# A change to a kernel

A Trainium2 kernel in raw Bass. Each change is traced through the code before it is run; then its result is given, and at the end why.

## The inputs

From the reference program:

~~~python
kernel_name = 'mk_xattn_seq_d2_seqx_r4_93c8c7'
~~~

The reference program's inputs, by name, type and shape:

~~~text
x: float32 [4, 512, 320]
ctx_768: float32 [4, 1601, 192]
L0_xattn_n1_g: float32 [320]
L0_xattn_n1_b: float32 [320]
L0_xattn_q1: float32 [320, 320]
L0_xattn_k1: float32 [320, 320]
L0_xattn_v1: float32 [320, 320]
L0_xattn_o1_w: float32 [320, 320]
L0_xattn_o1_b: float32 [320]
L0_xattn_n2_g: float32 [320]
L0_xattn_n2_b: float32 [320]
L0_xattn_q2: float32 [320, 320]
L0_xattn_k2: float32 [192, 320]
L0_xattn_v2: float32 [192, 320]
L0_xattn_o2_w: float32 [320, 320]
L0_xattn_o2_b: float32 [320]
L0_xattn_n3_g: float32 [320]
L0_xattn_n3_b: float32 [320]
L0_xattn_ff_w1: float32 [320, 2560]
L0_xattn_ff_b1: float32 [2560]
L0_xattn_ff_w2: float32 [1280, 320]
L0_xattn_ff_b2: float32 [320]
L1_xattn_n1_g: float32 [320]
L1_xattn_n1_b: float32 [320]
L1_xattn_q1: float32 [320, 320]
L1_xattn_k1: float32 [320, 320]
L1_xattn_v1: float32 [320, 320]
L1_xattn_o1_w: float32 [320, 320]
L1_xattn_o1_b: float32 [320]
L1_xattn_n2_g: float32 [320]
L1_xattn_n2_b: float32 [320]
L1_xattn_q2: float32 [320, 320]
L1_xattn_k2: float32 [192, 320]
L1_xattn_v2: float32 [192, 320]
L1_xattn_o2_w: float32 [320, 320]
L1_xattn_o2_b: float32 [320]
L1_xattn_n3_g: float32 [320]
L1_xattn_n3_b: float32 [320]
L1_xattn_ff_w1: float32 [320, 2560]
L1_xattn_ff_b1: float32 [2560]
L1_xattn_ff_w2: float32 [1280, 320]
L1_xattn_ff_b2: float32 [320]
~~~

## The kernel

This version passes the check below. Parts that the changes do not touch are left out, as marked.

~~~python
from contextlib import ExitStack
import concourse.bass as bass
from concourse import mybir
F32 = mybir.dt.float32
F32R = mybir.dt.float32r
ALU = mybir.AluOpType
ACT = mybir.ActivationFunctionType
AX_X = mybir.AxisListType.X
P = 128
B, T, D = 4, 512, 320
L = 2
J, C = 1601, 192
H, DH = 20, 16
F = 4 * D
EPS = 1e-5
HG = 4
G = H // HG
TT = T // P
KC = 3
DC = [(c * P, min(P, D - c * P)) for c in range(KC)]
CC = C // 2
JP = J + 1
JT = (J + P - 1) // P
JN = [(n, min(512, JP - n)) for n in range(0, JP, 512)]
FM = F // P
RING = 3
DRING = 4
QK_RING = 3
class Attn:
    def __init__(self, keys, key_rows, units, unit_at, stage, slot0, kt0, num0):
        self.keys = keys
        self.kt = len(key_rows)
        self.key_rows = key_rows
        self.units = units
        self.unit_at = unit_at
        self.mt_at = self.kt - 1
        self.stage = stage
        self.slots = 4 * self.kt + 2
        self.slot0, self.kt0, self.num0 = slot0, kt0, num0
    def turn_slot(self, g):
        if isinstance(g, int):
            return self.slot0 + (0 if g == 0 else g * self.slots - 1)
        return g * self.slots + (self.slot0 - 1)
    def bank_at(self, g):
        return g * (4 + 2 * len(self.units)) + (POS[self.stage] + 2 * len(self.units))
def spread(n, kt, first, last):
    at = [0] * kt
    for i in range(n):
        at[first + i * (last - first + 1) // n] += 1
    return at
HALF = 802
SELF_UNITS = [(h, (q, q + 1), 0, T) for h in range(HG) for q in range(0, TT, 2)]
CROSS_UNITS = [(h, (q,), n, min(HALF, JP - n)) for h in range(HG) for q in range(TT) for n in (0, HALF)]
SELF = Attn(T, [P] * TT, SELF_UNITS, spread(len(SELF_UNITS), TT, 1, 3), "max1", 0, 0, 0)
CROSS = Attn(JP, [min(P, J - k * P) for k in range(JT)], CROSS_UNITS, spread(len(CROSS_UNITS), JT, 2, 11),
             "max2", G * SELF.slots, G * SELF.kt, G)
SLOTS = G * (SELF.slots + CROSS.slots)
KTS = G * (SELF.kt + CROSS.kt)
GROUPS = 2 * G
KT_CREDIT = 2 + TT
assert SELF.slots % RING == 0 and CROSS.slots % RING == 0 and SELF.kt0 % 2 == 0 and CROSS.kt0 % 2 == 0
STAGES = [("t1", KC, 1, 0), ("q1", KC, 1, 0), ("k1", KC, 1, 0), ("v1", TT, 1, 3),
# ... lines 63 to 66 left out
POS, COUNT, WIDTH, SKIP = {}, {}, {}, {}
BANKS = 0
for _name, _n, _w, _skip in STAGES:
    POS[_name], COUNT[_name], WIDTH[_name], SKIP[_name] = BANKS, _n, _w, _skip
    BANKS += _n * _w + _skip
assert BANKS % DRING == 0 and all(POS[s] % DRING == 0 for s in ("max1", "max2", "ff1"))
def done(stage, i=None):
    return POS[stage] + (COUNT[stage] if i is None else i + 1) * WIDTH[stage]
def begin(stage, i):
    return POS[stage] + (i + 1) * WIDTH[stage]
def step(stage, i):
    return WIDTH[stage] + (SKIP[stage] if i == COUNT[stage] - 1 else 0)
KEY_JOBS = [(c, n, cols) for n, cols in JN for c in range(KC)]
ROW_JOBS = [(c, 0, T) for c in range(KC)]
QK0 = {"q1": 0, "k1": KC, "q2": 2 * KC, "k2": 3 * KC}
QK_TILES = 3 * KC + len(KEY_JOBS)
assert QK_TILES % QK_RING == 0
STACK = {"q": (0, 1, 0), "k": (0, 0, 1)}
K_ROWS = 3 * DH
Q_ROWS = 64
STAGE_DMAS = 4
STORE_DMAS = 3
SMALL = ["q1", "k1", "v1", "q2"]
def blocks_kernel(nc, x, ctx_in, w, out):
    es = ExitStack()
    with es:
        def sb(name, shape, dt=F32):
            return es.enter_context(nc.sbuf_tensor(name, shape, dt))
        def sem(name):
            return es.enter_context(nc.semaphore(name))
# ... lines 97 to 101 left out
        brow = sb("brow", [P, 3, D])
        gcol = sb("gcol", [P, 3, 2, KC])
        b1col = sb("b1col", [P, 2, FM])
        X = sb("X", [P, TT, D])
        HN = sb("HN", [P, TT, D])
        hT = sb("hT", [P, KC, T])
        stats = sb("stats", [P, TT, 6])
        mv = sb("mv", [P, TT, 2])
        rstd = sb("rstd", [P, 2, TT])
        CT = sb("CT", [P, JT, C])
        cT_OA = sb("cT_OA", [P, 2 * JP])
        cT = cT_OA[0:CC, :].rearrange("p (c n) -> p c n", c=2)
        OA = cT_OA[:, 0:(G + 1) * T].rearrange("p (g n) -> p g n", g=G + 1)
        V_uT = sb("V_uT", [P, FM * T])
        V = V_uT[:, 0:JT * D].rearrange("p (k n) -> p k n", k=JT)
        uT = V_uT[:, :].rearrange("p (m n) -> p m n", m=FM)
        KS = sb("KS", [P, 2, 2, JP], F32R)
        QS = sb("QS", [P, 2, HG, T], F32R)
        VS = sb("VS", [P, 2, JT, HG, 32])
        ET = sb("ET", [P, 2, HG, T])
        QK = ET[:, :, :, :].rearrange("p a h n -> p (a h) n")
        OU = sb("OU", [P, T])
        RD = sb("RD", [P, TT, HG])
        mx = sb("mx", [P, TT, HG, 2])
        nm = sb("nm", [P, TT, HG])
        MS = sb("MS", [P, TT, 2, 2, 2])
        MT = sb("MT", [2 * HG, T])
# ... lines 129 to 131 left out
        pd = [es.enter_context(nc.psum_tensor(f"pd{i}", [P, 2, 512], F32)) for i in range(DRING // 2)]
        pr = [es.enter_context(nc.psum_tensor(f"pr{i}", [P, 512], F32)) for i in range(RING)]
        po = es.enter_context(nc.psum_tensor("po", [P, 512], F32))
        def bank(pos):
            return pd[(pos % DRING) // 2][:, pos % 2, :]
        def split_tile(q, part, rows, cols):
            return QK[0:rows, 2 * (q % QK_RING) + part, 0:cols]
        scr = {k: nc.dram_tensor("scr_" + k, (H, Q_ROWS if k[0] == "q" else K_ROWS, JP if k == "k2" else T), F32,
# ... lines 140 to 145 left out
        x_in = sem("x_in")
        ctx_loaded = sem("ctx_loaded")
        wff1_in = [sem(f"wff1_in{i}") for i in range(2)]
        bank_ready = sem("bank_ready")
        bank_free = sem("bank_free")
        slot_ready = sem("slot_ready")
        slot_free = sem("slot_free")
        high_ready = sem("high_ready")
        stored = [sem(f"stored{i}") for i in range(QK_RING)]
        stats_done = sem("stats_done")
# ... lines 156 to 159 left out
        bias_done = sem("bias_done")
        staged = sem("staged")
        vals_staged = sem("vals_staged")
        keys_done = sem("keys_done")
# ... lines 164 to 167 left out
        x_stored = sem("x_stored")
        passed = sem("passed")
        block = es.enter_context(nc.Block())
        def alone(eng):
            eng.sem_inc(passed, 1)
        def pairs(eng, group):
            with eng.Fori(0, G // 2) as i:
                group(i * 2, 0)
                group(i * 2 + 1, 1)
            group(G - 1, 0)
        W_LOADS = 4 * KC + 2 * HG + 2 + 3 + 6 * KC + 2
# ... lines 179 to 181 left out
        CONSTS = 6
        @block.sync
        def _(sp):
            sp.dma_start(out.rearrange("b (s p) d -> (b s) (p d)", p=32),
                         x.rearrange("b (s p) d -> (b s) (p d)", p=32)).then_inc(x_copied, 16)
            for s in stored:
                sp.sem_inc(s, 16 * STORE_DMAS)
            sp.sem_inc(max_in, 32)
            sp.wait_ge(x_copied, 16)
            sp.wait_ge(consts, CONSTS)
            ones = CT[0:2, :, :].rearrange("p t c -> p (t c)")[:, 0:JP]
            for par in range(2):
                for pair in range(2):
                    for e in (0, 64):
                        sp.dma_start(KS[e + 3 * DH:e + 3 * DH + 2, par, pair, :].bitcast(F32), ones
                                     ).then_inc(ones_in, 16)
            sp.wait_ge(zeroed, len(cleared))
            for k in ("q1", "q2"):
                for h in (0, H // 2):
                    sp.dma_start(scr[k][h:h + H // 2, K_ROWS:Q_ROWS, :].rearrange("h r n -> r h n"),
                                 V_uT[0:Q_ROWS - K_ROWS, :].rearrange("p (h n) -> p h n", h=H // 2)
                                 ).then_inc(ones_in, 16)
            sp.wait_ge(ones_in, 16 * 12)
            with sp.Fori(0, L) as l:
                def load(dst, src):
                    sp.dma_start(dst, src).then_inc(w_in, 16)
                def layer(name):
                    a = w[name]
                    return a[bass.ds(l, 1)].rearrange(
                        "l " + " ".join("abc"[:len(a.shape) - 1]) + " -> (l a) " + " ".join("bc"[:len(a.shape) - 2]))
# ... lines 212 to 229 left out
                with sp.Fori(0, B) as b:
                    it = l * B + b
                    entry = out[bass.ds(b, 1)].rearrange("b (t p) d -> p (b t) d", p=P)
                    sp.dma_start(X[:, :, :], entry).then_inc(x_in, 16)
                    full = (JT - 1) * P
                    sp.dma_start(CT[:, 0:JT - 1, :], ctx_in[bass.ds(b, 1), 0:full, :].rearrange(
                        "b (t p) c -> p (b t) c", p=P)).then_inc(ctx_loaded, 16)
                    sp.dma_start(CT[0:J - full, JT - 1, :], ctx_in[bass.ds(b, 1), full:J, :].rearrange(
                        "b p c -> (b p) c")).then_inc(ctx_loaded, 16)
                    def store(kind, jobs):
                        for i, (c, n0, cols) in enumerate(jobs):
                            q, (r, m) = QK0[kind] + i, DC[c]
                            sp.wait_ge(bank_free, it * BANKS + DRING + done(kind, i))
                            for k, part in enumerate(STACK[kind[0]]):
                                sp.dma_start(scr[kind][r // DH:(r + m) // DH, k * DH:(k + 1) * DH, n0:n0 + cols],
                                             split_tile(q, part, m, cols)).then_inc(stored[q % QK_RING], 16)
                    def wait_stored(tiles):
                        for s in range(QK_RING):
                            n = (tiles - s + QK_RING - 1) // QK_RING
                            sp.wait_ge(stored[s], it * (16 * STORE_DMAS * QK_TILES // QK_RING) + 16 * STORE_DMAS * (1 + n))
                            alone(sp)
                    def attention(a, qs, ks):
                        def group(g, par):
                            sp.wait_ge(keys_done, it * KTS + g * a.kt + (KT_CREDIT + a.kt0 - a.kt))
                            for e in range(2):
                                sp.dma_start(KS[64 * e:64 * e + K_ROWS, par, :, 0:a.keys].bitcast(F32),
                                             ks[bass.ds(g * HG + e, HG // 2, 2), :, :].rearrange("h r n -> r h n")
                                             ).then_inc(staged, 16)
                                sp.dma_start(QS[64 * e:64 * e + Q_ROWS, par, e::2, :].bitcast(F32),
                                             qs[bass.ds(g * HG + e, HG // 2, 2), :, :].rearrange("h r n -> r h n")
                                             ).then_inc(staged, 16)
                            sp.wait_ge(slot_free, it * SLOTS + RING + 1 + a.turn_slot(g))
                            for e in range(2):
                                r = 64 * e + K_ROWS
                                sp.dma_start(QS[r:r + 2, par, e::2, :].bitcast(F32), MT[4 * e:4 * e + 4, :]
                                             ).then_inc(max_in, 16)
                        group(0, 0)
                        with sp.Fori(0, G // 2) as i:
                            group(i * 2 + 1, 1)
                            group(i * 2 + 2, 0)
# ... lines 270 to 273 left out
                    store("q2", ROW_JOBS)
                    store("k2", KEY_JOBS)
                    wait_stored(QK_TILES)
                    attention(CROSS, scr["q2"], scr["k2"])
                    with sp.Fori(0, FM // 2) as i:
                        for a in range(2):
                            m = i * 2 + a
                            sp.wait_ge(bank_ready, it * BANKS + m * 2 + (POS["ff1"] - 2))
                            for v in range(2):
                                for c, (r, rows) in enumerate(DC):
                                    sp.dma_start(wff1[0:rows, a, c, v, :],
                                                 w["ff_w1"][bass.ds(l, 1), r:r + rows, bass.ds(m * P + v * F, P)
                                                            ].rearrange("l p n -> (l p) n")).then_inc(wff1_in[a], 16)
                    sp.wait_ge(bank_free, it * BANKS + DRING + BANKS)
                    sp.dma_start(entry, X[:, :, :]).then_inc(x_stored, 16)
                    sp.wait_ge(x_stored, it * 16 + 16)
                    alone(sp)
        @block.gpsimd
        def _(pool):
            gp = nc.gpsimd
            for t in cleared:
                gp.memset(t, 0.0).then_inc(zeroed, 1)
            pool.sem_inc(vals_staged, 1)
            gp.memset(minus_half[:, :], -0.5).then_inc(consts, 1)
            gp.memset(OU[:, :], 1.0).then_inc(consts, 1)
            gp.memset(CT[:, :, :], 1.0).then_inc(consts, 1)
            pool.wait_ge(zeroed, len(cleared))
            gp.affine_select(out=ident[:, :], in_=ident[:, :], compare_op=ALU.not_equal, fill=1.0,
                             base=0, pattern=[[-1, P]], channel_multiplier=1).then_inc(consts, 1)
            of_head = sel[:, :].rearrange("p (a m) -> p a m", a=HG)
            gp.affine_select(out=of_head, in_=of_head, compare_op=ALU.not_equal, fill=1.0,
                             base=-DH, pattern=[[-32, HG], [0, 32]], channel_multiplier=1).then_inc(consts, 1)
            gp.memset(VS[:, :, :, :, DH:DH + 1], 1.0).then_inc(consts, 1)
            with pool.Fori(0, L) as l:
                pool.wait_ge(w_in, l * (16 * W_LOADS) + 16 * W_LOADS)
                alone(pool)
                with pool.Fori(0, B) as b:
                    it = l * B + b
                    def norm_scale(i):
                        pool.wait_ge(mean_done, it * (3 * TT) + TT * (i + 1))
                        alone(pool)
                        gp.tensor_scalar(rstd[:, 0, :], mv[:, :, 1], EPS, None, ALU.add).then_inc(var_done, 1)
                        pool.wait_ge(var_done, it * 3 + i + 1)
                        gp.tensor_tensor(rstd[:, 1, :], rstd[:, 0, :], minus_half[:, :], ALU.pow
                                         ).then_inc(rstd_done, 1)
                        pool.wait_ge(norm_done, it * (3 * TT) + TT * (i + 1))
                        for t in range(TT):
                            gp.tensor_tensor(X[:, t, :], X[:, t, :], brow[:, i, :], ALU.add).then_inc(bias_done, 1)
                    def attention(a, stage):
                        def stage_values(g, par):
                            pool.wait_ge(keys_done, it * KTS + g * a.kt + (KT_CREDIT + a.kt0 - a.kt))
                            alone(pool)
                            for k in range(0, a.kt, 4):
                                n = min(4, a.kt - k)
                                ins = gp.tensor_copy(VS[:, par, k:k + n, :, 0:DH],
                                                     V[:, k:k + n, bass.ds(g * (HG * DH), HG * DH)].rearrange(
                                                         "p k (h d) -> p k h d", h=HG))
                            ins.then_inc(vals_staged, 1)
                        pool.wait_ge(bank_free, it * BANKS + DRING + done(stage))
                        alone(pool)
                        pairs(pool, stage_values)
                    norm_scale(0)
                    attention(SELF, "v1")
                    norm_scale(1)
                    attention(CROSS, "v2")
                    norm_scale(2)
        @block.scalar
        def _(act):
            act.sem_inc(slot_free, RING)
            act.sem_inc(sums_out, 1)
            with act.Fori(0, L) as l:
                act.wait_ge(w_in, l * (16 * W_LOADS) + 16 * W_LOADS)
                with act.Fori(0, B) as b:
                    it = l * B + b
                    def high(kind, jobs, scale):
                        for i, (c, n0, cols) in enumerate(jobs):
                            q, m = QK0[kind] + i, DC[c][1]
                            act.wait_ge(bank_ready, it * BANKS + done(kind, i))
                            act.wait_ge(stored[q % QK_RING], it * (16 * STORE_DMAS * QK_TILES // QK_RING) + 16 * STORE_DMAS * (1 + q // QK_RING))
                            nc.scalar.activation(split_tile(q, 0, m, cols).bitcast(F32R),
                                                 bank(POS[kind] + i)[0:m, 0:cols], ACT.Copy, scale=scale
                                                 ).then_inc(high_ready, 1)
                    def attention(a):
                        def turn(g, r, slot, skip=0):
                            act.wait_ge(max_in, it * (32 * GROUPS) + g * 32 + 32 * (a.num0 + 1))
                            act.wait_ge(slot_ready, it * SLOTS + slot + 1)
                            nc.scalar.copy(MT[:, :], pr[r % RING][0:2 * HG, :]).then_inc(slot_free, 1 + skip)
                        def group(g, par, last=False):
                            r, slot = 1, g * a.slots + (a.slot0 + 1)
                            for k, m in enumerate(a.key_rows):
                                act.wait_ge(keys_done, it * KTS + g * a.kt + (a.kt0 + k + KT_CREDIT - 1))
                                for h in range(HG):
                                    act.wait_ge(slot_ready, it * SLOTS + slot + 1)
                                    skip = last and k == a.kt - 1 and h == HG - 1
                                    nc.scalar.activation(ET[0:m, (par * a.kt + k) % 2, h, :], pr[r % RING][0:m, :],
                                                         ACT.Exp).then_inc(slot_free, 2 if skip else 1)
                                    r, slot = r + 1, slot + 1
                                if k == a.mt_at and not last:
                                    turn(g + 1, r, slot, skip=1)
                            act.wait_ge(keys_done, it * KTS + g * a.kt + (a.kt0 + a.kt + KT_CREDIT))
                            act.wait_ge(bank_free, it * BANKS + (a.bank_at(g) + 4 + DRING))
                            nc.scalar.copy(OU[:, :], po[:, :]).then_inc(sums_out, 1)
                        turn(0, 0, a.slot0)
                        with act.Fori(0, G // 2) as i:
                            group(i * 2, 0)
                            group(i * 2 + 1, 1)
                        group(G - 1, 0, last=True)
                    high("q1", ROW_JOBS, DH ** -0.5)
                    high("k1", ROW_JOBS, 1.0)
                    attention(SELF)
                    high("q2", ROW_JOBS, DH ** -0.5)
                    high("k2", KEY_JOBS, 1.0)
                    attention(CROSS)
                    with act.Fori(0, FM // 2) as i:
                        for j in range(2):
                            m = i * 2 + j
                            act.wait_ge(bank_ready, it * BANKS + m * 2 + (POS["ff1"] + 1))
                            act.wait_ge(bank_free, it * BANKS + m * 2 + (POS["ff1"] + DRING - 2))
                            nc.scalar.activation(ET[:, 0, j, :], bank(2 * j), ACT.Gelu,
                                                 bias=b1col[:, 1, bass.ds(m, 1)]).then_inc(gate_done, 1)
        @block.vector
        def _(dve):
            v = nc.vector
            dve.sem_inc(bank_free, DRING)
            with dve.Fori(0, L) as l:
                dve.wait_ge(w_in, l * (16 * W_LOADS) + 16 * W_LOADS)
                alone(dve)
                with dve.Fori(0, B) as b:
                    it = l * B + b
                    def normalise(i):
                        for t in range(TT):
                            v.bn_stats(stats[:, t, :], X[:, t, :]).then_inc(stats_done, 1)
                        for t in range(TT):
                            dve.wait_ge(stats_done, it * (3 * TT) + TT * i + t + 1)
                            alone(dve)
                            v.bn_aggr(mv[:, t, :], stats[:, t, :]).then_inc(mean_done, 1)
                        dve.wait_ge(rstd_done, it * 3 + i + 1)
                        for t in range(TT):
                            v.tensor_scalar(HN[:, t, :], X[:, t, :], mv[:, t, 0:1], rstd[:, 1, t:t + 1],
                                            ALU.subtract, ALU.mult).then_inc(norm_done, 1)
                        stage = f"t{i + 1}"
                        for c, (r, m) in enumerate(DC):
                            dve.wait_ge(bank_ready, it * BANKS + done(stage, c))
                            v.tensor_scalar(hT[0:m, c, :], bank(POS[stage] + c)[0:m, :], gcol[0:m, i, 0, c:c + 1],
                                            gcol[0:m, i, 1, c:c + 1], ALU.mult, ALU.add
                                            ).then_inc(bank_free, step(stage, c))
                    def low(kind, jobs, scale):
                        for i, (c, n0, cols) in enumerate(jobs):
                            q, m = QK0[kind] + i, DC[c][1]
                            dve.wait_ge(high_ready, it * QK_TILES + q + 1)
                            v.scalar_tensor_tensor(split_tile(q, 1, m, cols), bank(POS[kind] + i)[0:m, 0:cols],
                                                   scale, split_tile(q, 0, m, cols), ALU.mult, ALU.subtract
                                                   ).then_inc(bank_free, step(kind, i))
                    def take_values(stage, rows, groups):
                        dve.wait_ge(vals_staged, it * GROUPS + groups + 1)
                        for k, m in enumerate(rows):
                            dve.wait_ge(bank_ready, it * BANKS + done(stage, k))
                            v.tensor_copy(V[0:m, k, :], bank(POS[stage] + k)[0:m, 0:D]
                                          ).then_inc(bank_free, step(stage, k))
                    def attention(a):
                        def maxima(g, at):
                            for u, (h, qts, n0, cols) in enumerate(a.units):
                                dve.wait_ge(bank_ready, it * BANKS + at + (2 * u + 2))
                                both = pd[u % 2]
                                if a is SELF:
                                    v.reduce_max(mx[:, qts[0]:qts[0] + 2, h, 0], both[:, :, 0:cols], AX_X
                                                 ).then_inc(bank_free, 2)
                                else:
                                    v.reduce_max(mx[:, qts[0], h, n0 // HALF:n0 // HALF + 1],
                                                 both[:, :, :].rearrange("p a n -> p (a n)")[:, 0:cols], AX_X
                                                 ).then_inc(bank_free, 2)
                            dve.wait_ge(bank_free, it * BANKS + at + (2 * len(a.units) + DRING))
                            by_parity = nm[:, :, :].rearrange("p t (b e) -> p t e b", e=2)
                            v.tensor_reduce(nm[:, :, :], mx[:, :, :, 0:1 if a is SELF else 2], AX_X, ALU.max,
                                            negate=True).then_inc(max_steps, 1)
                            dve.wait_ge(max_steps, it * (3 * GROUPS) + g * 3 + (3 * a.num0 + 1))
                            v.tensor_copy(MS[:, :, :, 0, :].bitcast(F32R), by_parity).then_inc(max_steps, 1)
                            dve.wait_ge(max_steps, it * (3 * GROUPS) + g * 3 + (3 * a.num0 + 2))
                            v.tensor_tensor(MS[:, :, :, 1, :], by_parity, MS[:, :, :, 0, :], ALU.subtract
                                            ).then_inc(max_steps, 1)
                        def divide(g, at):
                            dve.wait_ge(bank_ready, it * BANKS + at + 2)
                            v.reciprocal(RD[:, :, :].rearrange("p t h -> p (t h)"), pd[0][:, 0, 0:TT * HG]
                                         ).then_inc(bank_free, 2)
                            dve.wait_ge(bank_ready, it * BANKS + at + 4)
                            dst = OA[:, G, :] if g is G else OA[:, bass.ds(g, 1), :].rearrange("p g n -> p (g n)")
                            v.tensor_tensor(dst, pd[1][:, 0, :], OU[:, :], ALU.mult).then_inc(bank_free, 2)
                        maxima(0, POS[a.stage])
                        with dve.Fori(0, G - 1) as i:
                            divide(i, a.bank_at(i))
                            maxima(i + 1, a.bank_at(i) + 4)
                        divide(G - 1, a.bank_at(G - 1))
                        divide(G, a.bank_at(G - 1) + 4)
                    def add_to_x(stage, biases):
                        for t in range(TT):
                            dve.wait_ge(bias_done, it * (3 * TT) + TT * biases + t + 1)
                            dve.wait_ge(bank_ready, it * BANKS + done(stage, t))
                            v.tensor_tensor(X[:, t, :], bank(POS[stage] + t)[:, 0:D], X[:, t, :], ALU.add
                                            ).then_inc(bank_free, step(stage, t))
                        dve.wait_ge(bank_free, it * BANKS + DRING + done(stage))
                        alone(dve)
# ... lines 475 to 483 left out
                    for c in range(2):
                        for i, (n0, cols) in enumerate(JN):
                            j = c * len(JN) + i
                            dve.wait_ge(bank_ready, it * BANKS + done("tc", j))
                            if n0 + cols > J:
                                v.tensor_copy(cT[:, c, J:JP], bank(POS["tc"] + j)[0:CC, J - 1 - n0:J - n0])
# ... lines 490 to 497 left out
                    with dve.Fori(0, FM // 2) as i:
                        for j in range(2):
# ... lines 500 to 502 left out
                            v.scalar_tensor_tensor(uT[:, bass.ds(m, 1), :].rearrange("p m n -> p (m n)"),
                                                   bank(2 * j + 1), b1col[:, 0, bass.ds(m, 1)], ET[:, 0, j, :],
                                                   ALU.add, ALU.mult).then_inc(bank_free, 2)
                    add_to_x("ff2", 2)
        @block.tensor
        def _(pe):
            mm = nc.tensor.matmul
            pe.sem_inc(keys_done, KT_CREDIT)
            pe.wait_ge(zeroed, len(cleared))
            pe.wait_ge(consts, CONSTS)
            pe.wait_ge(ones_in, 16 * 12)
            with pe.Fori(0, L) as l:
                pe.wait_ge(w_in, l * (16 * W_LOADS) + 16 * W_LOADS)
                alone(pe)
                with pe.Fori(0, B) as b:
                    it = l * B + b
                    def turn_norm(i):
                        stage = f"t{i + 1}"
                        for c, (r, m) in enumerate(DC):
                            pe.wait_ge(bank_free, it * BANKS + begin(stage, c))
                            alone(pe)
                            for t in range(TT):
                                if c == 0:
                                    pe.wait_ge(norm_done, it * (3 * TT) + TT * i + t + 1)
                                ins = nc.tensor.transpose(bank(POS[stage] + c)[0:m, t * P:(t + 1) * P],
                                                          HN[:, t, r:r + m], ident[:, :])
                            ins.then_inc(bank_ready, step(stage, c))
                    def project(kind):
                        for c, (r, m) in enumerate(DC):
                            pe.wait_ge(bank_free, it * BANKS + begin(kind, c))
                            for k in range(KC):
                                ins = mm(bank(POS[kind] + c)[0:m, :], wsq[kind][:, k, r:r + m], hT[:, k, :],
                                         start=k == 0, stop=k == KC - 1)
                            ins.then_inc(bank_ready, step(kind, c))
                    def attention(a):
                        def unit(par, u, at):
                            h, qts, n0, cols = a.units[u]
                            pe.wait_ge(bank_free, it * BANKS + at + (2 * u + 2))
                            if a is SELF:
                                parts = [(q, j, 0, cols) for j, q in enumerate(qts)]
                            else:
                                parts = [(qts[0], 0, n0, 512), (qts[0], 1, n0 + 512, cols - 512)]
                            for q, j, n, width in parts:
                                ins = mm(pd[u % 2][:, j, 0:width], QS[:, par, h, q * P:(q + 1) * P],
                                         KS[:, par, h // 2, n:n + width], start=True, stop=True)
                            ins.then_inc(bank_ready, 2)
                        def turn_max(g, r, slot, skip=0):
                            pe.wait_ge(slot_free, it * SLOTS + slot + 1)
                            pe.wait_ge(max_steps, it * (3 * GROUPS) + g * 3 + 3 * (a.num0 + 1))
                            for q in range(TT):
                                ins = mm(pr[r % RING][0:2 * HG, q * P:(q + 1) * P],
                                         MS[:, q, :, :, :].rearrange("p e a b -> p (e a b)"), ident[:, :],
                                         start=True, stop=True)
                            ins.then_inc(slot_ready, 1 + skip)
                        def weigh(g, par, k):
                            m = a.key_rows[k]
                            for h in range(HG):
                                n = 4 * (k + 1)
                                if h == 0:
                                    pe.wait_ge(slot_free, it * SLOTS + g * a.slots + (a.slot0 + 1 + n + RING))
                                ins = mm(po[32 * h:32 * h + 32, :], VS[0:m, par, k, h, :],
                                         ET[0:m, (par * a.kt + k) % 2, h, :], start=k == 0, stop=k == a.kt - 1)
                            ins.then_inc(keys_done, 1)
                        def turn_divisors(g, at):
                            pe.wait_ge(sums_out, it * GROUPS + g + (a.num0 + 1))
                            pe.wait_ge(bank_free, it * BANKS + at + 2)
                            for q in range(TT):
                                ins = mm(pd[0][:, 0, q * HG:(q + 1) * HG], OU[:, q * P:(q + 1) * P], sel[:, ::32],
                                         start=True, stop=True)
                            ins.then_inc(bank_ready, 2)
                        def spread_reciprocals(at):
                            pe.wait_ge(bank_free, it * BANKS + at + (DRING + 2))
                            for q in range(TT):
                                for h in range(HG):
                                    ins = mm(pd[1][32 * h:32 * h + 32, 0, q * P:(q + 1) * P],
                                             RD[:, q, h:h + 1].to_broadcast([P, 32]), ident[:, :],
                                             start=True, stop=True)
                            ins.then_inc(bank_ready, 2)
                        def group(g, par, last=False):
                            r, slot, u = 1, g * a.slots + (a.slot0 + 1), 0
                            at = a.bank_at(g)
                            if not last:
                                nxt = g + 1
                            pe.wait_ge(max_in, it * (32 * GROUPS) + g * 32 + 32 * (a.num0 + 2))
                            for k, m in enumerate(a.key_rows):
                                for h in range(HG):
                                    pe.wait_ge(slot_free, it * SLOTS + slot + 1)
                                    skip = last and k == a.kt - 1 and h == HG - 1
                                    mm(pr[r % RING][0:m, :], KS[:, par, h // 2, k * P:k * P + m], QS[:, par, h, :],
                                       start=True, stop=True).then_inc(slot_ready, 2 if skip else 1)
                                    r, slot = r + 1, slot + 1
                                    if k == 0 and h == 2:
                                        turn_divisors(g, at)
                                if k == 1:
                                    spread_reciprocals(at)
                                if not last:
                                    if u == 0 and a.unit_at[k]:
                                        pe.wait_ge(staged, it * (16 * STAGE_DMAS * GROUPS) + nxt * (16 * STAGE_DMAS)
                                                   + 16 * STAGE_DMAS * (a.num0 + 1))
                                    for _ in range(a.unit_at[k]):
                                        unit(1 - par, u, at + 4)
                                        u += 1
                                if k == 1:
                                    pe.wait_ge(vals_staged, it * GROUPS + g + (a.num0 + 2))
                                if k:
                                    weigh(g, par, k - 1)
                                if k == a.mt_at and not last:
                                    turn_max(nxt, r, slot, skip=1)
                            weigh(g, par, a.kt - 1)
                            if last:
                                turn_divisors(G, at + 4)
                                spread_reciprocals(at + 4)
                        pe.wait_ge(staged, it * (16 * STAGE_DMAS * GROUPS) + 16 * STAGE_DMAS * (a.num0 + 1))
                        for u in range(len(a.units)):
                            unit(0, u, POS[a.stage])
# ... lines 618 to 622 left out
                    def project_out(kind):
                        pe.wait_ge(bank_free, it * BANKS + (DRING + POS[kind]))
                        for t in range(TT):
                            pe.wait_ge(bank_free, it * BANKS + begin(kind, t))
                            for g in range(G):
                                ins = mm(bank(POS[kind] + t)[:, 0:D], OA[:, g + 1, t * P:(t + 1) * P], wo[kind][:, g, :],
                                         start=g == 0, stop=g == G - 1)
                            ins.then_inc(bank_ready, step(kind, t))
                    turn_norm(0)
                    pe.wait_ge(bank_free, it * BANKS + (DRING + done("t1")))
                    project("q1")
                    project("k1")
                    for t in range(TT):
                        pe.wait_ge(bank_free, it * BANKS + begin("v1", t))
                        for k in range(KC):
                            ins = mm(bank(POS["v1"] + t)[:, 0:D], hT[:, k, t * P:(t + 1) * P], wsq["v1"][:, k, :],
                                     start=k == 0, stop=k == KC - 1)
                        ins.then_inc(bank_ready, step("v1", t))
                    attention(SELF)
                    project_out("o1")
# ... lines 643 to 691 left out
_W = ["n1_g", "n1_b", "q1", "k1", "v1", "o1_w", "o1_b", "n2_g", "n2_b", "q2", "k2", "v2", "o2_w", "o2_b",
      "n3_g", "n3_b", "ff_w1", "ff_b1", "ff_w2", "ff_b2"]
def kernel(**inputs):
# ... lines 695 to 703 left out
    aps = {name: nc.dram_tensor(name, a.shape, mybir.dt.from_np(a.dtype), kind="ExternalInput").ap()
           for name, a in arrays.items()}
    out = nc.dram_tensor("out_dram", (B, T, D), F32, kind="ExternalOutput").ap()
# ... lines 707 to 709 left out
~~~

## The check

Each version is built for the chip and then run in the instruction-level simulator with its race detector on. The run must end, and the outputs must be finite and agree with the reference within bounds. A version can fail by a data race, a semaphore race, a deadlock, NaN or inf, wrong values, a read of memory that it has not written, or a refusal by the build. The simulator fills memory that was never written with NaN and refuses most reads of bytes that still belong to an earlier tile. The race detector takes semaphore waits and drains, with what follows from them, as order. Queue order serves between TensorE's matmuls and transposes, except in the row-tile case below; on another engine it does not order a compute instruction's write after an earlier compute instruction's read, whatever the distance. It also counts as data races, when nothing orders them, two engines on one PSUM bank and 32-partition quadrant, reads included; two matmuls from different row tiles of one tiling mode into one bank and quadrant; and two Pool instructions in which different Q7 cores both read or both write the same 16 partitions, the cores being counted from each operand's start partition. A wait on an engine's compute instruction covers its earlier compute instructions. Most reads of SBUF or PSUM bytes last written under another tensor's name are refused, padding included.

## Change 1, to the kernel above

~~~diff
--- before.py
+++ after.py
@@ -27,20 +27,20 @@
 DRING = 4
 QK_RING = 3
 class Attn:
-    def __init__(self, keys, key_rows, units, unit_at, stage, slot0, kt0, num0):
+    def __init__(self, keys, key_rows, units, unit_at, mt_at, stage, slot0, kt0, num0):
         self.keys = keys
         self.kt = len(key_rows)
         self.key_rows = key_rows
         self.units = units
         self.unit_at = unit_at
-        self.mt_at = self.kt - 1
+        self.mt_at = mt_at
         self.stage = stage
         self.slots = 4 * self.kt + 2
         self.slot0, self.kt0, self.num0 = slot0, kt0, num0
     def turn_slot(self, g):
-        if isinstance(g, int):
-            return self.slot0 + (0 if g == 0 else g * self.slots - 1)
-        return g * self.slots + (self.slot0 - 1)
+        if isinstance(g, int) and g == 0:
+            return self.slot0
+        return g * self.slots + (self.slot0 + 1 - self.slots + 4 * (self.mt_at + 1))
     def bank_at(self, g):
         return g * (4 + 2 * len(self.units)) + (POS[self.stage] + 2 * len(self.units))
 def spread(n, kt, first, last):
@@ -51,8 +51,8 @@
 HALF = 802
 SELF_UNITS = [(h, (q, q + 1), 0, T) for h in range(HG) for q in range(0, TT, 2)]
 CROSS_UNITS = [(h, (q,), n, min(HALF, JP - n)) for h in range(HG) for q in range(TT) for n in (0, HALF)]
-SELF = Attn(T, [P] * TT, SELF_UNITS, spread(len(SELF_UNITS), TT, 1, 3), "max1", 0, 0, 0)
-CROSS = Attn(JP, [min(P, J - k * P) for k in range(JT)], CROSS_UNITS, spread(len(CROSS_UNITS), JT, 2, 11),
+SELF = Attn(T, [P] * TT, SELF_UNITS, [2, 3, 3, 0], 2, "max1", 0, 0, 0)
+CROSS = Attn(JP, [min(P, J - k * P) for k in range(JT)], CROSS_UNITS, spread(len(CROSS_UNITS), JT, 1, 10), 11,
              "max2", G * SELF.slots, G * SELF.kt, G)
 SLOTS = G * (SELF.slots + CROSS.slots)
 KTS = G * (SELF.kt + CROSS.kt)
@@ -70,6 +70,7 @@
     POS[_name], COUNT[_name], WIDTH[_name], SKIP[_name] = BANKS, _n, _w, _skip
     BANKS += _n * _w + _skip
 assert BANKS % DRING == 0 and all(POS[s] % DRING == 0 for s in ("max1", "max2", "ff1"))
+UNIT_PLACES = {0: (), 1: (3,), 2: (1, 4), 3: (0, 2, 4), 4: (0, 1, 3, 4)}
 def done(stage, i=None):
     return POS[stage] + (COUNT[stage] if i is None else i + 1) * WIDTH[stage]
 def begin(stage, i):
@@ -103,6 +104,7 @@
         gcol = sb("gcol", [P, 3, 2, KC])
         b1col = sb("b1col", [P, 2, FM])
         X = sb("X", [P, TT, D])
+        XN = sb("XN", [P, TT, D])
         HN = sb("HN", [P, TT, D])
         hT = sb("hT", [P, KC, T])
         stats = sb("stats", [P, TT, 6])
@@ -187,6 +189,7 @@
             for s in stored:
                 sp.sem_inc(s, 16 * STORE_DMAS)
             sp.sem_inc(max_in, 32)
+            sp.sem_inc(x_stored, 16)
             sp.wait_ge(x_copied, 16)
             sp.wait_ge(consts, CONSTS)
             ones = CT[0:2, :, :].rearrange("p t c -> p (t c)")[:, 0:JP]
@@ -202,6 +205,15 @@
                                  V_uT[0:Q_ROWS - K_ROWS, :].rearrange("p (h n) -> p h n", h=H // 2)
                                  ).then_inc(ones_in, 16)
             sp.wait_ge(ones_in, 16 * 12)
+            def load_entry(b):
+                full = (JT - 1) * P
+                sp.dma_start(XN[:, :, :], out[bass.ds(b, 1)].rearrange("b (t p) d -> p (b t) d", p=P)
+                             ).then_inc(x_in, 16)
+                sp.dma_start(CT[:, 0:JT - 1, :], ctx_in[bass.ds(b, 1), 0:full, :].rearrange(
+                    "b (t p) c -> p (b t) c", p=P)).then_inc(ctx_loaded, 16)
+                sp.dma_start(CT[0:J - full, JT - 1, :], ctx_in[bass.ds(b, 1), full:J, :].rearrange(
+                    "b p c -> (b p) c")).then_inc(ctx_loaded, 16)
+            load_entry(0)
             with sp.Fori(0, L) as l:
                 def load(dst, src):
                     sp.dma_start(dst, src).then_inc(w_in, 16)
@@ -230,12 +242,6 @@
                 with sp.Fori(0, B) as b:
                     it = l * B + b
                     entry = out[bass.ds(b, 1)].rearrange("b (t p) d -> p (b t) d", p=P)
-                    sp.dma_start(X[:, :, :], entry).then_inc(x_in, 16)
-                    full = (JT - 1) * P
-                    sp.dma_start(CT[:, 0:JT - 1, :], ctx_in[bass.ds(b, 1), 0:full, :].rearrange(
-                        "b (t p) c -> p (b t) c", p=P)).then_inc(ctx_loaded, 16)
-                    sp.dma_start(CT[0:J - full, JT - 1, :], ctx_in[bass.ds(b, 1), full:J, :].rearrange(
-                        "b p c -> (b p) c")).then_inc(ctx_loaded, 16)
                     def store(kind, jobs):
                         for i, (c, n0, cols) in enumerate(jobs):
                             q, (r, m) = QK0[kind] + i, DC[c]
@@ -250,7 +256,8 @@
                             alone(sp)
                     def attention(a, qs, ks):
                         def group(g, par):
-                            sp.wait_ge(keys_done, it * KTS + g * a.kt + (KT_CREDIT + a.kt0 - a.kt))
+                            if not (isinstance(g, int) and g == 0):
+                                sp.wait_ge(slot_ready, it * SLOTS + g * a.slots + (a.slot0 - a.slots + 1))
                             for e in range(2):
                                 sp.dma_start(KS[64 * e:64 * e + K_ROWS, par, :, 0:a.keys].bitcast(F32),
                                              ks[bass.ds(g * HG + e, HG // 2, 2), :, :].rearrange("h r n -> r h n")
@@ -274,6 +281,11 @@
                     store("q2", ROW_JOBS)
                     store("k2", KEY_JOBS)
                     wait_stored(QK_TILES)
+                    sp.wait_ge(bias_done, it * (3 * TT) + TT)
+                    alone(sp)
+                    sp.wait_ge(bank_free, it * BANKS + DRING + done("tc"))
+                    alone(sp)
+                    load_entry((b + 1) % B)
                     attention(CROSS, scr["q2"], scr["k2"])
                     with sp.Fori(0, FM // 2) as i:
                         for a in range(2):
@@ -286,7 +298,7 @@
                                                             ].rearrange("l p n -> (l p) n")).then_inc(wff1_in[a], 16)
                     sp.wait_ge(bank_free, it * BANKS + DRING + BANKS)
                     sp.dma_start(entry, X[:, :, :]).then_inc(x_stored, 16)
-                    sp.wait_ge(x_stored, it * 16 + 16)
+                    sp.wait_ge(x_stored, it * 16 + 32)
                     alone(sp)
         @block.gpsimd
         def _(pool):
@@ -317,8 +329,11 @@
                         gp.tensor_tensor(rstd[:, 1, :], rstd[:, 0, :], minus_half[:, :], ALU.pow
                                          ).then_inc(rstd_done, 1)
                         pool.wait_ge(norm_done, it * (3 * TT) + TT * (i + 1))
+                        if i == 0:
+                            pool.wait_ge(x_stored, it * 16 + 16)
                         for t in range(TT):
-                            gp.tensor_tensor(X[:, t, :], X[:, t, :], brow[:, i, :], ALU.add).then_inc(bias_done, 1)
+                            gp.tensor_tensor(X[:, t, :], (X if i else XN)[:, t, :], brow[:, i, :], ALU.add
+                                             ).then_inc(bias_done, 1)
                     def attention(a, stage):
                         def stage_values(g, par):
                             pool.wait_ge(keys_done, it * KTS + g * a.kt + (KT_CREDIT + a.kt0 - a.kt))
@@ -354,22 +369,23 @@
                                                  bank(POS[kind] + i)[0:m, 0:cols], ACT.Copy, scale=scale
                                                  ).then_inc(high_ready, 1)
                     def attention(a):
-                        def turn(g, r, slot, skip=0):
+                        def turn(g, r, slot):
                             act.wait_ge(max_in, it * (32 * GROUPS) + g * 32 + 32 * (a.num0 + 1))
-                            act.wait_ge(slot_ready, it * SLOTS + slot + 1)
-                            nc.scalar.copy(MT[:, :], pr[r % RING][0:2 * HG, :]).then_inc(slot_free, 1 + skip)
+                            act.wait_ge(slot_ready, it * SLOTS + slot + 2)
+                            nc.scalar.copy(MT[:, :], pr[r % RING][0:2 * HG, :]).then_inc(slot_free, 1)
                         def group(g, par, last=False):
                             r, slot = 1, g * a.slots + (a.slot0 + 1)
                             for k, m in enumerate(a.key_rows):
                                 act.wait_ge(keys_done, it * KTS + g * a.kt + (a.kt0 + k + KT_CREDIT - 1))
                                 for h in range(HG):
-                                    act.wait_ge(slot_ready, it * SLOTS + slot + 1)
-                                    skip = last and k == a.kt - 1 and h == HG - 1
+                                    act.wait_ge(slot_ready, it * SLOTS + slot + 2)
+                                    skip = k == a.kt - 1 and h == HG - 1
                                     nc.scalar.activation(ET[0:m, (par * a.kt + k) % 2, h, :], pr[r % RING][0:m, :],
                                                          ACT.Exp).then_inc(slot_free, 2 if skip else 1)
                                     r, slot = r + 1, slot + 1
                                 if k == a.mt_at and not last:
-                                    turn(g + 1, r, slot, skip=1)
+                                    turn(g + 1, r, slot)
+                                    r, slot = r + 1, slot + 1
                             act.wait_ge(keys_done, it * KTS + g * a.kt + (a.kt0 + a.kt + KT_CREDIT))
                             act.wait_ge(bank_free, it * BANKS + (a.bank_at(g) + 4 + DRING))
                             nc.scalar.copy(OU[:, :], po[:, :]).then_inc(sums_out, 1)
@@ -401,15 +417,16 @@
                 with dve.Fori(0, B) as b:
                     it = l * B + b
                     def normalise(i):
+                        src = X if i else XN
                         for t in range(TT):
-                            v.bn_stats(stats[:, t, :], X[:, t, :]).then_inc(stats_done, 1)
+                            v.bn_stats(stats[:, t, :], src[:, t, :]).then_inc(stats_done, 1)
                         for t in range(TT):
                             dve.wait_ge(stats_done, it * (3 * TT) + TT * i + t + 1)
                             alone(dve)
                             v.bn_aggr(mv[:, t, :], stats[:, t, :]).then_inc(mean_done, 1)
                         dve.wait_ge(rstd_done, it * 3 + i + 1)
                         for t in range(TT):
-                            v.tensor_scalar(HN[:, t, :], X[:, t, :], mv[:, t, 0:1], rstd[:, 1, t:t + 1],
+                            v.tensor_scalar(HN[:, t, :], src[:, t, :], mv[:, t, 0:1], rstd[:, 1, t:t + 1],
                                             ALU.subtract, ALU.mult).then_inc(norm_done, 1)
                         stage = f"t{i + 1}"
                         for c, (r, m) in enumerate(DC):
@@ -508,6 +525,7 @@
         def _(pe):
             mm = nc.tensor.matmul
             pe.sem_inc(keys_done, KT_CREDIT)
+            pe.sem_inc(slot_ready, 1)
             pe.wait_ge(zeroed, len(cleared))
             pe.wait_ge(consts, CONSTS)
             pe.wait_ge(ones_in, 16 * 12)
@@ -546,18 +564,18 @@
                                 ins = mm(pd[u % 2][:, j, 0:width], QS[:, par, h, q * P:(q + 1) * P],
                                          KS[:, par, h // 2, n:n + width], start=True, stop=True)
                             ins.then_inc(bank_ready, 2)
-                        def turn_max(g, r, slot, skip=0):
+                        def turn_max(g, r, slot):
                             pe.wait_ge(slot_free, it * SLOTS + slot + 1)
                             pe.wait_ge(max_steps, it * (3 * GROUPS) + g * 3 + 3 * (a.num0 + 1))
                             for q in range(TT):
                                 ins = mm(pr[r % RING][0:2 * HG, q * P:(q + 1) * P],
                                          MS[:, q, :, :, :].rearrange("p e a b -> p (e a b)"), ident[:, :],
                                          start=True, stop=True)
-                            ins.then_inc(slot_ready, 1 + skip)
-                        def weigh(g, par, k):
+                            ins.then_inc(slot_ready, 1)
+                        def weigh(g, par, k, last):
                             m = a.key_rows[k]
                             for h in range(HG):
-                                n = 4 * (k + 1)
+                                n = 4 * (k + 1) + (1 if k > a.mt_at and not last else 0)
                                 if h == 0:
                                     pe.wait_ge(slot_free, it * SLOTS + g * a.slots + (a.slot0 + 1 + n + RING))
                                 ins = mm(po[32 * h:32 * h + 32, :], VS[0:m, par, k, h, :],
@@ -581,34 +599,38 @@
                         def group(g, par, last=False):
                             r, slot, u = 1, g * a.slots + (a.slot0 + 1), 0
                             at = a.bank_at(g)
-                            if not last:
-                                nxt = g + 1
+                            nxt = g + 1
+                            def next_unit(k, place, u):
+                                places = (3, 4) if k == 0 else UNIT_PLACES[a.unit_at[k]]
+                                if last or place not in places[:a.unit_at[k]]:
+                                    return u
+                                if u == 0:
+                                    pe.wait_ge(staged, it * (16 * STAGE_DMAS * GROUPS) + nxt * (16 * STAGE_DMAS)
+                                               + 16 * STAGE_DMAS * (a.num0 + 1))
+                                unit(1 - par, u, at + 4)
+                                return u + 1
                             pe.wait_ge(max_in, it * (32 * GROUPS) + g * 32 + 32 * (a.num0 + 2))
                             for k, m in enumerate(a.key_rows):
                                 for h in range(HG):
                                     pe.wait_ge(slot_free, it * SLOTS + slot + 1)
-                                    skip = last and k == a.kt - 1 and h == HG - 1
+                                    skip = k == a.kt - 1 and h == HG - 1
                                     mm(pr[r % RING][0:m, :], KS[:, par, h // 2, k * P:k * P + m], QS[:, par, h, :],
                                        start=True, stop=True).then_inc(slot_ready, 2 if skip else 1)
                                     r, slot = r + 1, slot + 1
                                     if k == 0 and h == 2:
                                         turn_divisors(g, at)
-                                if k == 1:
-                                    spread_reciprocals(at)
-                                if not last:
-                                    if u == 0 and a.unit_at[k]:
-                                        pe.wait_ge(staged, it * (16 * STAGE_DMAS * GROUPS) + nxt * (16 * STAGE_DMAS)
-                                                   + 16 * STAGE_DMAS * (a.num0 + 1))
-                                    for _ in range(a.unit_at[k]):
-                                        unit(1 - par, u, at + 4)
-                                        u += 1
+                                    if k == 0 and h == 3:
+                                        spread_reciprocals(at)
+                                    u = next_unit(k, h, u)
                                 if k == 1:
                                     pe.wait_ge(vals_staged, it * GROUPS + g + (a.num0 + 2))
                                 if k:
-                                    weigh(g, par, k - 1)
+                                    weigh(g, par, k - 1, last)
+                                u = next_unit(k, 4, u)
                                 if k == a.mt_at and not last:
-                                    turn_max(nxt, r, slot, skip=1)
-                            weigh(g, par, a.kt - 1)
+                                    turn_max(nxt, r, slot)
+                                    r, slot = r + 1, slot + 1
+                            weigh(g, par, a.kt - 1, last)
                             if last:
                                 turn_divisors(G, at + 4)
                                 spread_reciprocals(at + 4)
~~~

### Trace

1. Hunks in order.
 - `Attn`: `mt_at` becomes an argument and `turn_slot` is rewritten.
 - SELF gets units `[2, 3, 3, 0]` and `mt_at` 2. CROSS gets `spread(32, 13, 1, 10)` and 11. `UNIT_PLACES` is new.
 - New SBUF tensor `XN`, 5120 bytes per partition.
 - SP: credit of 16 on `x_stored`; `load_entry` fills `XN` and `CT`, once before the loops and once per trip before CROSS; the old load of `X` goes; staging waits on `slot_ready`, not `keys_done`; the final wait becomes `it * 16 + 32`.
 - Pool: the first bias add reads `XN`, writes `X`, and waits on `x_stored`.
 - ACT: `slot_ready` waits rise by one, the skip moves to every group's last Exp, and the turn sits mid-group.
 - DVE: `normalise(0)` reads `XN`.
 - PE: credit of 1 on `slot_ready`, the turn mid-group, units between heads, `spread_reciprocals` at k = 0, and `weigh` with a shifted count.

2. Slot count. SELF.slots = 18, CROSS.kt = 13, CROSS.slots = 54, SLOTS = 360. SELF group 0 starts at slot 1; keys 0..2 take 1..12, the turn 13, key 3 takes 14..17, and slot 17 adds 2, passing over 18. Group 1 starts at 19, and 19 % 3 = 1 agrees with `r = 1`. The last group has 73..88 plus the skip, so CROSS begins at 90. A CROSS non-last group is 52 + 1 + 1 = 54; its turn for g = 1 is at 90+1+48 = 139. `turn_slot(1)` for SELF gives 18+0+1-18+12 = 13, and for CROSS 54+90+1-54+48 = 139. Both agree.

3. Can `slot + 2` pass early? After slot s the semaphore is 1 + s + 1. For slot 17 it is 18 before and 20 after; ACT asks 19. For slot 19 it is 20 before and 21 after; ACT asks 21. Each wait needs its own matmul.

4. PSUM ring reuse. `slot_free` starts at 3. Slot 19 (bank 1) asks 20, met once slot 16 is freed. Slot 20 (bank 2) asks 21; before slot 17 is freed the value is 20, afterwards 22. Slot 21 (bank 0) asks 22, and its last user was slot 15. At the stage boundary, slot 91 (bank 1) asks 92; before slot 88 is freed the value is 91, then 93. No ACT read meets a PE write in a bank.

5. `weigh`. For k = 3 in SELF group 0, n = 17 and the wait is 0+1+17+3 = 21. After slot 17's Exp `slot_free` is 22, before it 20. For k = 2, n = 12 and the wait is 16, met when slots 0..12 are freed, key 2's last Exp included. In the last group n stays 16: 72+1+16+3 = 92, with 91 before slot 88's Exp. In CROSS only k = 12 follows the turn. The `ET` guard on `keys_done` is unaltered and still requires the weigh two keys back.

6. Does the new staging wait protect KS and QS? For SELF g = 2 it asks 18+1 = 19, which needs slot 17, the last score of group 0 on parity 0. The units of that group are earlier on PE. The Trainium skill's TensorE page says matmuls complete in program order. For g = 1 on the first trip it asks 1, met by the credit, but no staged data occupies parity 1 yet, and `ones_in` had been awaited. For CROSS g = 1 it asks 91, reached by slot 88's double increment, past SELF group 3.

7. With g = 0 no wait remains. CROSS g = 0 overwrites parity 0, read by SELF group 4. SP first passes `store("q2", ...)` and `wait_stored(QK_TILES)`; those rest on `bank_free` from `low`, on `high_ready`, and on q2 matmuls queued after SELF on PE. The next trip's SELF g = 0 follows the wait for all BANKS. Ordered.

8. Could staging collide with the maximum rows? `QS[64 * e:64 * e + Q_ROWS, ...]` rewrites the rows that `MT` filled two groups ago. PE waited on `max_in` before those scores, and SP waits on the scores, so the writes are ordered. The next `MT` transfer follows turn_slot(g), hence all units of g, hence `staged`. ACT waits on `max_in` before rewriting `MT`.

9. Unit placement. SELF k = 0 uses `(3, 4)`, k = 1 and 2 use `(0, 2, 4)`: 2+3+3 = 8 units, all before `turn_max` at k = 2. CROSS counts over k = 1..10 are three or four, with table entries for both, and sum to 32. At k = 0, head 2 issues the divisors, then head 3 calls `spread_reciprocals(at)` before `next_unit`. The bank order is at, at+2, at+4, as DVE's `divide` then `maxima` expects. Unit 0 asks at+6, meaning the reciprocal has released pd[0]; unit 1 asks at+8, meaning the multiply has released pd[1].

10. Is there a cycle? Divisors of group g wait on `sums_out` from ACT's copy after group g-1; its last `weigh` is already issued. Reciprocals wait only on DVE. Unit 0 waits on staging of g+1, which needs group g-1's scores and turn g, both past. Turn g+1 waits on DVE maxima, whose units are all issued. ACT then meets the turn between the same keys as PE. No engine waits on its own later work. `OU` is rewritten only after `bank_free` at+4+DRING, once its divide is done.

11. `XN` lifetime. The first fill is after `x_copied`; later fills read `out[(b + 1) % B]`, either the initial copy or a store whose `x_stored` SP awaited. Readers are DVE `bn_stats` and `tensor_scalar`, and Pool's add. SP waits `bias_done` it*12+4; Pool had waited all four `norm_done`, so every reader precedes the refill. DVE's wait on `x_in` is in omitted lines (attention, kernel are partly left out); the diff keeps one 16-step per trip, and the second fill follows the bias adds of the first. The final spare fill has no reader.

12. `CT`. The pre-loop fill follows `ones_in`, closing the ones DMAs' reads. The refill follows `bank_free` at done("tc"), after the transposes. Each trip still adds 32 to `ctx_loaded`.

13. `X`. Pool writes it under `x_stored` it*16+16: credit alone at it = 0, the prior store at it = 1. SP's wait of it*16+32 needs the current store. DVE's residual add waits on `bias_done`. Both Pool operands are SBUF.

14. Dropping the reload of `X` lets DVE enter the next trip sooner. Is a same-engine hazard exposed? `stats` is rewritten after `rstd_done`, which follows `bn_aggr`; `mv` and HN after `bank_ready` of the transposes, which follow `norm_done`; `hT` under `bank_ready` from later PE work. All have waits.

15. Space and legality. Printed tensors come to about 140 KB before `XN`; weight tensors are left out, so no total is formed, and 5 KB is small growth. `(b + 1) % B` is a register expression; nothing printed refuses it.

16. The riskiest access is the staging of KS/QS under `slot_ready` rather than `keys_done`; `sp.wait_ge(slot_ready, it * SLOTS + g * a.slots + (a.slot0 - a.slots + 1))` closes it with the skip count of step 2. The remaining doubt is the modulo expression and omitted lines. The forecast is a pass.

Verdict before the run: it passes the check (chance of passing: 86 in 100).

### Result

The version failed with a semaphore race.

~~~text
SemaphoreRace: The program ends on core 0 but no engine of the core is ordered after these semaphore increments. Wait for each on core 0 before the program ends (a plain Pool drain also waits for Pool's own DMAs):
  semaphore $106 ctx_loaded: SP (I-458) (incremented it to 288)
~~~

## Trying a fix

The message says that the program can end while SP's increment of `ctx_loaded` to 288 is not ordered before its end. `load_entry` runs once before the loops and once in each of `L * B` = 8 trips, nine times in all. Each call adds 32 to `ctx_loaded`, so 9 * 32 = 288, while eight trips consume 256. The ninth fill comes from `load_entry((b + 1) % B)` in the last trip. Step 11 noted that this fill has no reader, but not that its completion needs a wait. The same call brings `x_in` to 9 * 16 = 144 with no later trip to consume it; the message does not name it. SP issues both, so waits for both totals after its loops end the program in order and keep the prefetch unchanged.

~~~diff
--- before.py
+++ after.py
@@ -301,4 +301,8 @@
                     sp.wait_ge(x_stored, it * 16 + 32)
                     alone(sp)
+            sp.wait_ge(x_in, 16 * (L * B + 1))
+            alone(sp)
+            sp.wait_ge(ctx_loaded, 32 * (L * B + 1))
+            alone(sp)
         @block.gpsimd
         def _(pool):
~~~

The two waits ask for 144 and 288, exactly the totals of nine fills, so they can be met and they cover every increment of the spare fill. They stand after both loops, hence they cannot block another engine inside its loops. No tensor is added, and `passed` gains two increments. What remains is a fault in left-out lines or wrong values that the end-of-program report hid, and that weighs little. Chance of passing: 91 in 100.

The patched version passed the check.

The run confirms that the waits after SP's loops cure the semaphore race, on the simulator only, as the patched version was not run on a chip. The prefetch of change 1 stays whole; only SP's end now waits for the spare fill. The `x_in` wait was not tested without the other, so its need is not proven. Skipping `load_entry` in the last trip is another place to mend, but it was not run.

## Why change 1 failed

The deciding rule comes from the message: an engine must be ordered after every DMA's increment before the program ends. In the passing kernel the load stood at the head of each trip and was for that trip's own use, so eight loads served eight trips.

After the change, SP's later `x_stored` waits concern other DMAs, and they left the increment of `ctx_loaded` to 288 open, as the message shows.

Whether a chip is harmed was not run. The final output store is awaited and the spare data is unread.

The trace in hindsight. Step 11 reached the place and let it go: "The final spare fill has no reader." It asked only whether some reader could see wrong bytes, and assumed that a fill nobody reads needs no wait. Step 12 noted "Each trip still adds 32 to `ctx_loaded`" but did not add the call before the loops, so the total over the program was never formed.

The printed lines gave it: `load_entry(0)`, `load_entry((b + 1) % B)` inside `sp.Fori(0, B)`, and an SP block that ends after the `x_stored` wait. The waits on `ctx_loaded` and `x_in` themselves stand in left-out lines. That they serve only eight fills is inferred from the passing kernel, which had only eight, and from the diff, which changes none of them; the message confirms it for `ctx_loaded`. The check also lists a semaphore race among the ways to fail. The trace asked whether waits might pass early and whether they might close a cycle, but not about increments left unawaited at the end. Step 16 then wrongly forecast a pass and left its doubt on the modulo expression, which the patched version keeps and which passed, and on omitted lines.

The slot and bank numbers of steps 2 to 6 and 9, recounted, agree with the code.

To carry over. When a load is moved one trip ahead with a wrapped index, count the increments over the whole program against the last wait; a spare final DMA still needs a wait that covers it before the end (for Pool's own DMAs a plain Pool drain also serves), even if nothing reads its data.
